# A change to a kernel

A Trainium2 kernel in Tile for eight cores. Each change is traced through the code before it is run; then its result is given, and at the end why.

## The reference

~~~python
import numpy as np
import jax
import jax.numpy as jnp
def _softmax(x, axis=-1):
    return jax.nn.softmax(x, axis=axis)
def _gelu(x):
    return jax.nn.gelu(x, approximate=True)
def _silu(x):
    return jax.nn.silu(x)
def _sigmoid(x):
    return jax.nn.sigmoid(x)
def _layernorm(x, axis=-1, eps=1e-05):
    m = jnp.mean(x, axis=axis, keepdims=True)
    v = jnp.var(x, axis=axis, keepdims=True)
    return (x - m) / jnp.sqrt(v + eps)
def _scatter_add(tgt, idx, src, axis=0):
    return tgt.at[idx].add(src)
def _segment_sum(src, seg, n):
    return jax.ops.segment_sum(src, seg, n)
kernel_name = 'mk_adaln_ffn_d1_seqx_r2_6b2e8a'
def setup_float32(seed: int=0):
    np.random.seed(seed)
    _w = jnp.asarray
    def _rec_inputs():
        import jax
        import jax.numpy as jnp
        _rk = jax.random.key(0)
        x = -0.000125 + 0.9999 * jax.random.normal(jax.random.fold_in(_rk, 1), (32, 128, 2048), jnp.float32)
        _lenS = 128 - jax.random.randint(jax.random.fold_in(_rk, 7), (32,), 0, max(1, 128 // 4) + 1, jnp.int32)
        _lenS2 = 128 - jax.random.randint(jax.random.fold_in(_rk, 8), (32,), 0, max(1, 128 // 4) + 1, jnp.int32)
        cond_128 = 0.0061147 + 1.02565 * jax.random.normal(jax.random.fold_in(_rk, 11), (32, 128), jnp.float32)
        return (x, cond_128)
    x, cond_128 = _rec_inputs()
    def _L0_cond_setup():
        import jax, jax.numpy as jnp
        import numpy as np
        K = 8
        T = 1.0
        D_EMBD = 128
        IN_C = 128
        OUT_C = 128
        BS = 32
        H = 2048
        HID = 128
        key = jax.random.key(0)
        ks = jax.random.split(key, 10)
        s = lambda fan_in: 1.0 / np.sqrt(fan_in)
        return {'x': jax.random.normal(ks[0], (BS, IN_C, H), dtype=jnp.float32), 'embedding': jax.random.normal(ks[1], (BS, D_EMBD), dtype=jnp.float32), 'W0': jax.random.normal(ks[2], (D_EMBD, HID), dtype=jnp.float32) * s(D_EMBD), 'b0': jnp.zeros((HID,), dtype=jnp.float32), 'W1': jax.random.normal(ks[3], (HID, HID), dtype=jnp.float32) * s(HID), 'b1': jnp.zeros((HID,), dtype=jnp.float32), 'W2': jax.random.normal(ks[4], (HID, K), dtype=jnp.float32) * s(HID), 'b2': jnp.zeros((K,), dtype=jnp.float32), 'weight': jax.random.normal(ks[5], (K, OUT_C, IN_C, 1), dtype=jnp.float32) * s(IN_C), 'bias_k': jax.random.normal(ks[6], (K, OUT_C), dtype=jnp.float32) * 0.1}
    _L0_cond_all = _L0_cond_setup()
    _L0_cond_in = {k: v for k, v in _L0_cond_all.items() if k in ('W0', 'b0', 'W1', 'b1', 'W2', 'b2', 'weight', 'bias_k')}
    del _L0_cond_all
    def _L0_ffn_setup():
        import jax, jax.numpy as jnp
        import numpy as np
        @jax.custom_vjp
        def ste_sign(w):
            return jnp.sign(w)
        def _ste_fwd(w):
            return (jnp.sign(w), w)
        def _ste_bwd(w, g):
            mask = ((w > -1) & (w < 1)).astype(g.dtype)
            return (g * mask,)
        ste_sign.defvjp(_ste_fwd, _ste_bwd)
        key = jax.random.key(0)
        k = jax.random.split(key, 6)
        B, S, H, O, E = (4, 1024, 2048, 2048, 8)
        return {'x': jax.random.normal(k[0], (B, S, H), dtype=jnp.float32), 'weight': jax.random.normal(k[1], (O, H), dtype=jnp.float32) * 0.02, 'bias': jax.random.normal(k[2], (O,), dtype=jnp.float32) * 0.02, 'gate_w': jax.random.normal(k[3], (E, H), dtype=jnp.float32) * 0.02, 'in_channel_scale': jax.random.normal(k[4], (E, H), dtype=jnp.float32), 'out_channel_scale': jax.random.normal(k[5], (E, O), dtype=jnp.float32)}
    _L0_ffn_all = _L0_ffn_setup()
    _L0_ffn_in = {k: v for k, v in _L0_ffn_all.items() if k in ('weight', 'bias', 'gate_w', 'in_channel_scale', 'out_channel_scale')}
    del _L0_ffn_all
    return {'x': x, 'cond_128': cond_128, 'L0_cond_W0': _L0_cond_in['W0'], 'L0_cond_b0': _L0_cond_in['b0'], 'L0_cond_W1': _L0_cond_in['W1'], 'L0_cond_b1': _L0_cond_in['b1'], 'L0_cond_W2': _L0_cond_in['W2'], 'L0_cond_b2': _L0_cond_in['b2'], 'L0_cond_weight': _L0_cond_in['weight'], 'L0_cond_bias_k': _L0_cond_in['bias_k'], 'L0_ffn_weight': _L0_ffn_in['weight'], 'L0_ffn_bias': _L0_ffn_in['bias'], 'L0_ffn_gate_w': _L0_ffn_in['gate_w'], 'L0_ffn_in_channel_scale': _L0_ffn_in['in_channel_scale'], 'L0_ffn_out_channel_scale': _L0_ffn_in['out_channel_scale']}
def reference_float32(x, cond_128, L0_cond_W0, L0_cond_b0, L0_cond_W1, L0_cond_b1, L0_cond_W2, L0_cond_b2, L0_cond_weight, L0_cond_bias_k, L0_ffn_weight, L0_ffn_bias, L0_ffn_gate_w, L0_ffn_in_channel_scale, L0_ffn_out_channel_scale):
    import jax
    import jax.numpy as jnp
    def _L0_cond_ref(x, embedding, W0, b0, W1, b1, W2, b2, weight, bias_k):
        import jax, jax.numpy as jnp
        import numpy as np
        K = 8
        T = 1.0
        D_EMBD = 128
        IN_C = 128
        OUT_C = 128
        BS = 32
        H = 2048
        HID = 128
        h = jax.nn.gelu(embedding @ W0 + b0, approximate=False)
        h = jax.nn.gelu(h @ W1 + b1, approximate=False)
        att = jax.nn.softmax((h @ W2 + b2) / T, axis=-1)
        agg_w = jnp.einsum('bk,koi->boi', att, weight[..., 0])
        agg_b = att @ bias_k
        out = jnp.einsum('boi,bih->boh', agg_w, x) + agg_b[:, :, None]
        return out
    def _L0_ffn_ref(x, weight, bias, gate_w, in_channel_scale, out_channel_scale):
        import jax, jax.numpy as jnp
        import numpy as np
        @jax.custom_vjp
        def ste_sign(w):
            return jnp.sign(w)
        def _ste_fwd(w):
            return (jnp.sign(w), w)
        def _ste_bwd(w, g):
            mask = ((w > -1) & (w < 1)).astype(g.dtype)
            return (g * mask,)
        ste_sign.defvjp(_ste_fwd, _ste_bwd)
        B, S, H = x.shape
        xf = x.reshape(-1, H)
        router_logits = xf @ gate_w.T
        routing = jax.nn.softmax(router_logits.astype(jnp.float32), axis=1).astype(x.dtype)
        in_scale = routing @ in_channel_scale
        out_scale = routing @ out_channel_scale
        wb = ste_sign(weight)
        out = xf * in_scale @ wb.T * out_scale + bias
        return out.reshape(B, S, -1)
    x = x + _L0_ffn_ref(_L0_cond_ref(x, cond_128, L0_cond_W0, L0_cond_b0, L0_cond_W1, L0_cond_b1, L0_cond_W2, L0_cond_b2, L0_cond_weight, L0_cond_bias_k), L0_ffn_weight, L0_ffn_bias, L0_ffn_gate_w, L0_ffn_in_channel_scale, L0_ffn_out_channel_scale)
    return x
_drawn_inputs = setup_float32
def setup_float32(seed=0):
    import zlib
    import numpy as np
    out = dict(_drawn_inputs(seed))
    spreads = {'L0_cond_b0': (0.0, 0.1), 'L0_cond_b1': (0.0, 0.1), 'L0_cond_b2': (0.0, 0.1)}
    factors = {'L0_ffn_bias': 6.988}
    for name, (base, spread) in spreads.items():
        noise = np.random.default_rng([zlib.crc32(name.encode()), seed]).standard_normal(out[name].shape)
        drawn = base * np.exp(spread * noise) if base else spread * noise
        out[name] = jnp.asarray(drawn.astype(out[name].dtype))
    for name, factor in factors.items():
        out[name] = (out[name] * factor).astype(out[name].dtype)
    return out
def setup_inputs():
    return {k: jnp.asarray(v).astype(jnp.bfloat16) for k, v in setup_float32(0).items()}
def reference(**inputs):
    out = reference_float32(**{k: v.astype(jnp.float32) for k, v in inputs.items()})
    return jax.tree.map(lambda v: v.astype(jnp.bfloat16), out)
~~~

## The kernel

This version passes the check below.

~~~python
import concourse.bass as bass
import concourse.tile as tile
from concourse import mybir
from concourse.masks import make_identity
from concourse.libnrt import PhysicalAddress
from concourse.kernels.custom_comms.operand import get_peer_info
from concourse.replica_groups import logical_to_physical_core_id
from contextlib import ExitStack
BF = mybir.dt.bfloat16
F32 = mybir.dt.float32
I8 = mybir.dt.int8
ACTF = mybir.ActivationFunctionType
ALU = mybir.AluOpType
AX = mybir.AxisListType
CORES = ("core_a", "core_b", "hbm")
def input_shard_spec():
    return {
        "x": (CORES, None, None),
        "cond_128": (CORES, None),
    }
def kernel(tc, ins, outs):
    nc = tc.nc
    out = outs[0].rearrange("b o h -> (b o) h")
    P = 128
    NB = 4
    H = 2048
    HC = H // P
    NJ = 4
    JW = 512
    SL = JW // 8
    E = 8
    NR = NJ * NB + 4
    NW = 8
    ND = 7
    G = 16
    HH = HC // 2
    x = ins["x"]
    W = ins["L0_ffn_weight"].rearrange("(j r q) h -> j r q h", j=NJ, r=8)
    ET = mybir.EngineType
    PE, POOL, ACT, DVE = ET.PE, ET.Pool, ET.Activation, ET.DVE
    with ExitStack() as ctx:
        const = ctx.enter_context(tc.tile_pool(name="const", bufs=1))
        work = ctx.enter_context(tc.tile_pool(name="work", bufs=2))
        ps_z = ctx.enter_context(tc.tile_pool(name="ps_z", bufs=2, space=bass.MemoryType.PSUM))
        ps_s = ctx.enter_context(tc.tile_pool(name="ps_s", bufs=2, space=bass.MemoryType.PSUM))
        ps_m = ctx.enter_context(tc.tile_pool(name="ps_m", bufs=4, space=bass.MemoryType.PSUM))
        recv = const.tile([P, NR - ND - NW - 1, 7, JW], BF, name="recv")
        rx = nc.dram_tensor("rx_rounds", [7, ND, P, JW], BF)
        wt = const.tile([P, NJ, 2, 8, HH * SL], BF, name="wt")
        wi = const.tile([P, NJ, 2, 8, HH * SL], I8, name="wi")
        wts = const.tile([P, NJ, HC, SL], I8, name="wts")
        T1 = wi[:, 0].rearrange("p h r f -> p (h r f)").bitcast(BF).rearrange("p (r f) -> p r f", r=8)
        T2 = wi[:, 1].rearrange("p h r f -> p (h r f)").bitcast(BF).rearrange("p (r f) -> p r f", r=8)
        T4 = wi[:, 2].rearrange("p h r f -> p (h r f)").bitcast(BF).rearrange("p (r f) -> p r f", r=8)
        cc = ctx.enter_context(tc.collective(replica_groups=[list(range(8))], sems=2 * NJ + NR + 1,
                                             shared_outs=[recv[:], rx[:], wt[:], wi[:]]))
        sched = ExitStack()
        sched.enter_context(tc.manual_schedule(engines={PE, POOL, ACT, DVE}))
        def ctile(shape, dt, name):
            return const.tile(shape, dt, name=name)
        def column(v):
            return v.rearrange("(d o) -> d o", o=1)
        embT = ctile([P, NB], BF, "embT")
        W0 = ctile([P, P], BF, "W0")
        W1 = ctile([P, P], BF, "W1")
        W2 = ctile([P, E], BF, "W2")
        b01 = ctile([P, 2], BF, "b01")
        b0f = ctile([P, 1], F32, "b0f")
        b1f = ctile([P, 1], F32, "b1f")
        zero = ctile([P, 1], F32, "zero")
        warm = ctile([P, 2], F32, "warm")
        b2Pf = ctile([P, 1], F32, "b2Pf")
        b2 = ctile([P, E], BF, "b2")
        wkP = ctile([P, E, P], BF, "wkP")
        bkP = ctile([P, P], BF, "bkP")
        wn = ctile([P, H], BF, "wn")
        xs = [ctile([P, H], BF, f"x{b}") for b in range(NB)]
        fb = ctile([P, H], BF, "fb")
        sc = ctile([P, H], BF, "sc")
        oc = ctile([P, JW], BF, "oc")
        ident = ctile([P, P], BF, "ident")
        ones = ctile([P, P], BF, "ones")
        scr = xs[3]
        nc.vector.memset(scr[:, 0:JW], 0.0)
        nc.vector.memset(zero[:], 0.0)
        nc.vector.memset(ones[:], 1.0 / G)
        nc.vector.memset(bkP[:], 0.0)
        nc.vector.memset(sc[:], 0.0)
        us = [ctile([P, HC, P], BF, f"yT{b}") for b in range(NB)]
        wnb = [wn[:], us[NB - 1][:].rearrange("p c t -> p (c t)")]
        def load_w(j, eng, pid):
            k = j % 2
            eng.dma_start(out=wnb[j // 2][k * SL:(k + 1) * SL, :],
                          in_=W[j, bass.ds(pid, 1), :, :].rearrange("r q h -> (r q) h"))
        def load_fb(c0, c1):
            nc.gpsimd.dma_start(out=fb[:, c0:c1], in_=ins["L0_ffn_bias"][c0:c1].rearrange("(o k) -> o k", o=1)
                                .broadcast_to([P, c1 - c0]))
        half = H // 2
        nc.sync.dma_start(out=embT[:], in_=ins["cond_128"].rearrange("b d -> d b"),
                          allow_slow_non_contiguous=True)
        nc.scalar.dma_start(out=W0[:], in_=ins["L0_cond_W0"][:, :])
        nc.sync.dma_start(out=b01[:, 0:1], in_=column(ins["L0_cond_b0"]), allow_slow_non_contiguous=True)
        nc.scalar.dma_start(out=W1[:], in_=ins["L0_cond_W1"][:, :])
        nc.scalar.activation(warm[:, 0:1], zero[:], ACTF.Gelu)
        nc.sync.dma_start(out=b01[:, 1:2], in_=column(ins["L0_cond_b1"]), allow_slow_non_contiguous=True)
        nc.scalar.dma_start(out=xs[0][:, 0:half], in_=x[0, :, 0:half])
        pid_s = nc.sync.partition_id()
        load_w(0, nc.sync, pid_s)
        nc.scalar.dma_start(out=wkP[:], in_=ins["L0_cond_weight"].rearrange("k (g e) i u -> (k g) e (i u)", e=E))
        nc.sync.dma_start(out=xs[0][:, half:H], in_=x[0, :, half:H])
        nc.sync.dma_start(out=xs[1][:], in_=x[1])
        nc.gpsimd.dma_start(out=W2[:], in_=ins["L0_cond_W2"][:, :])
        nc.gpsimd.dma_start(out=b2[:], in_=ins["L0_cond_b2"].rearrange("(o k) -> o k", o=1).broadcast_to([P, E]))
        make_identity(nc, ident[:])
        nc.gpsimd.dma_start(out=bkP[:].rearrange("(k g) o -> k g o", g=G)[:, 0, :], in_=ins["L0_cond_bias_k"][:, :])
        nc.gpsimd.dma_start(out=sc[96:96 + E, :], in_=ins["L0_ffn_gate_w"][:, :])
        nc.gpsimd.dma_start(out=sc[0:E, :], in_=ins["L0_ffn_in_channel_scale"][:, :])
        nc.gpsimd.dma_start(out=sc[32:32 + E, :], in_=ins["L0_ffn_in_channel_scale"][:, :])
        for j in range(NJ):
            nc.gpsimd.dma_start(out=oc[32 * j:32 * j + E, :], in_=ins["L0_ffn_out_channel_scale"][:, j * JW:(j + 1) * JW])
        rpad, rT = [], []
        for i in range(2):
            rpad.append(ctile([P, 4, 32], BF, f"rpad{i}"))
            nc.gpsimd.memset(rpad[i][:], 0.0)
        for b in range(NB):
            rT.append(ctile([P, P], BF, f"rT{b}"))
        ob = [ctile([P, 2 * JW], BF, f"ob{t}") for t in range(NB)]
        S1, S2 = (wn[:, k * HH * P:(k + 1) * HH * P].rearrange("p (c t) -> p c t", t=P) for k in range(2))
        S4 = ctile([P, HH, P], BF, "S4")[:]
        pid_p = nc.gpsimd.partition_id()
        nc.vector.tensor_copy(b0f[:], b01[:, 0:1])
        nc.vector.tensor_copy(b1f[:], b01[:, 1:2])
        mask = ctile([P, G], BF, "mask")
        maskf = ctile([P, G], F32, "maskf")
        nc.vector.reduce_sum(maskf[:], ident[:].rearrange("p (k g) -> p g k", g=G), axis=AX.X)
        nc.vector.tensor_copy(mask[:], maskf[:])
        b2k = ctile([P, E], F32, "b2k")
        nc.vector.reduce_sum(b2k[:], ident[:].rearrange("p (k g) -> p k g", g=G), axis=AX.X)
        nc.vector.tensor_tensor(b2k[:], b2k[:], b2[:], ALU.mult)
        nc.vector.reduce_sum(b2Pf[:], b2k[:], axis=AX.X)
        W2r = ctile([P, E, G], BF, "W2r")
        nc.vector.tensor_copy(W2r[:], W2[:].unsqueeze(2).broadcast_to([P, E, G]))
        wps = ps_z.tile([P, JW], F32, name="wps", tag="z")
        def warm_pe(n, cols=JW):
            for _ in range(n):
                nc.tensor.matmul(wps[:, 0:cols], scr[:, 0:P], scr[:, 0:cols], start=True, stop=True)
        def mtile(name):
            return ps_m.tile([P, 512], F32, name=name, tag="m")
        def stile(name, shape, dt):
            return ps_s.tile(shape, dt, name=name, tag="s")
        warm_pe(5)
        h1p = mtile("h1p")
        nc.tensor.matmul(h1p[:, 0:NB], W0[:], embT[:], start=True, stop=True)
        h1 = ctile([P, NB], BF, "h1")
        nc.scalar.activation(h1[:], h1p[:, 0:NB], ACTF.Gelu, bias=b0f[:, 0:1])
        warm_pe(1)
        h2p = mtile("h2p")
        nc.tensor.matmul(h2p[:, 0:NB], W1[:], h1[:], start=True, stop=True)
        h2 = ctile([P, NB], BF, "h2")
        nc.scalar.activation(h2[:], h2p[:, 0:NB], ACTF.Gelu, bias=b1f[:, 0:1])
        nc.scalar.activation(warm[:, 1:2], zero[:], ACTF.Exp)
        warm_pe(2)
        attp = mtile("attp")
        lgTp = mtile("lgTp")
        for b in range(NB):
            nc.tensor.matmul(attp[:, b * E:(b + 1) * E], h2[:, b:b + 1].broadcast_to([P, P]), W2[:],
                             start=True, stop=True)
        nc.tensor.matmul(lgTp[:, 0:NB], W2r[:].rearrange("p k g -> p (k g)"), h2[:], start=True, stop=True)
        lg = ctile([P, NB, E], F32, "lg")
        nc.vector.tensor_tensor(lg[:], attp[:, 0:NB * E].rearrange("p (b k) -> p b k", k=E),
                                b2[:].unsqueeze(1).broadcast_to([P, NB, E]), ALU.add)
        mx = ctile([P, NB], F32, "mx")
        nc.vector.reduce_max(mx[:], lg[:], axis=AX.X)
        lgT = ctile([P, NB], F32, "lgT")
        nc.vector.scalar_tensor_tensor(lgT[:], lgTp[:, 0:NB], b2Pf[:, 0:1], mx[:], op0=ALU.add, op1=ALU.subtract)
        exT = ctile([P, NB], BF, "exT")
        nc.scalar.activation(exT[:], lgT[:], ACTF.Exp)
        sel = ctile([P, NB, G], BF, "sel")
        nc.vector.tensor_tensor(sel[:], mask[:].unsqueeze(1).broadcast_to([P, NB, G]),
                                exT[:].unsqueeze(2).broadcast_to([P, NB, G]), ALU.mult)
        def transpose_w(j):
            k = j % 2
            wp = stile("wp", [P, HC, SL], BF)
            for c in range(HC):
                nc.tensor.transpose(wp[:, c, :], wnb[j // 2][k * SL:(k + 1) * SL, c * P:(c + 1) * P],
                                    ident[k * SL:(k + 1) * SL, k * SL:(k + 1) * SL])
            for hh in range(2):
                cs = slice(hh * HH, (hh + 1) * HH)
                nc.scalar.activation(wts[:, j, cs, :], wp[:, cs, :], ACTF.Sign)
        def transpose_w23(h8):
            wp = stile("wp", [P, 8, P], BF)
            for c8 in range(8):
                c = 8 * h8 + c8
                nc.tensor.transpose(wp[:, c8, :], wnb[1][:, c * P:(c + 1) * P], ident[:])
            for j in (2, 3):
                nc.scalar.activation(wts[:, j, 8 * h8:8 * h8 + 8, :], wp[:, :, (j - 2) * SL:(j - 1) * SL], ACTF.Sign)
        def gather_w(j, hh):
            sem = cc.sems[2 * j + hh]
            cc.remote_dma_broadcast_einops(wi[:, j, hh], wts[:, j, hh * HH:(hh + 1) * HH, :].rearrange("p c q -> p (c q)"),
                                           remote_sem=sem, repeat="R p f -> S p R f")
            cc.wait_inc(sem, 16, acquire=[wi[:, j, hh]])
        def conv(eng, j, *quarters):
            for k in quarters:
                f = slice((k % 2) * (HH * SL // 2), (k % 2 + 1) * (HH * SL // 2))
                (nc.scalar.copy if eng is nc.scalar else eng.tensor_copy)(wt[:, j, k // 2, :, f], wi[:, j, k // 2, :, f])
        warm_pe(3)
        smp = mtile("smp")
        nc.tensor.matmul(smp[:, 0:NB], ones[:], exT[:], start=True, stop=True)
        rs = ctile([P, NB], F32, "rs")
        nc.vector.reciprocal(rs[:], smp[:, 0:NB])
        awp = ps_z.tile([P, E, NB * G], F32, name="awp", tag="z")
        for e in range(E):
            nc.tensor.matmul(awp[:, e, :], wkP[:, e, :], sel[:].rearrange("p b g -> p (b g)"), start=True, stop=True)
        aws = [ctile([P, P], BF, f"aw{b}") for b in range(NB)]
        def agg_evac(b):
            nc.vector.tensor_scalar(aws[b][:].rearrange("p (g e) -> p e g", e=E),
                                    awp[:].rearrange("p e (b g) -> p e b g", g=G)[:, :, b, :],
                                    rs[:, b:b + 1], None, op0=ALU.mult)
        att = ctile([P, NB], BF, "att")
        nc.vector.tensor_tensor(att[:], exT[:], rs[:], ALU.mult)
        agg_evac(0)
        abp = mtile("abp")
        for b in range(NB):
            nc.tensor.matmul(abp[:, b * P:(b + 1) * P], att[:, b:b + 1].broadcast_to([P, P]), bkP[:],
                             start=True, stop=True)
        ab = ctile([P, NB, P], F32, "ab")
        nc.vector.tensor_copy(ab[:].rearrange("p b t -> p (b t)"), abp[:])
        agg_evac(1)
        transpose_w(0)
        gather_w(0, 0)
        gather_w(0, 1)
        load_w(1, nc.gpsimd, pid_p)
        nc.gpsimd.dma_start(out=xs[2][:], in_=x[2])
        load_fb(0, JW)
        load_w(2, nc.gpsimd, pid_p)
        load_w(3, nc.gpsimd, pid_p)
        conv(nc.gpsimd, 0, 0, 2)
        def gate_t():
            gTp = stile("gTp", [P, HC * E], BF)
            for c in range(HC):
                nc.tensor.transpose(gTp[:, c * E:(c + 1) * E], sc[96:96 + E, c * P:(c + 1) * P],
                                    ident[96:96 + E, 96:96 + E])
            nc.vector.tensor_copy(gT[:].rearrange("p c e -> p (c e)"), gTp[:])
        gT = ctile([P, HC, E], BF, "gT")
        def y_part(b, biased_from=2, qs=(0, 2, 1, 3)):
            yT = us[b]
            for q in qs:
                yp = mtile("yp")
                biased = q >= biased_from
                if biased:
                    nc.tensor.matmul(yp[:], att[:, b:b + 1].broadcast_to([P, P]),
                                     bkP[:].unsqueeze(1).broadcast_to([P, 4, P]),
                                     start=True, stop=False, skip_group_check=True)
                for c4 in range(4):
                    c = q * 4 + c4
                    nc.tensor.matmul(yp[:, c4 * P:(c4 + 1) * P], xs[b][:, c * P:(c + 1) * P], aws[b][:],
                                     start=not biased, stop=True, skip_group_check=True)
                dst = yT[:, q * 4:(q + 1) * 4, :]
                src = yp[:].rearrange("p (c t) -> p c t", t=P)
                if biased:
                    nc.scalar.copy(dst, src)
                else:
                    nc.vector.tensor_tensor(dst, src, ab[:, b, :].unsqueeze(1).broadcast_to([P, 4, P]), ALU.add)
        def route_part(b, split=False):
            yT = us[b]
            lp = stile("lp", [P, E], F32)
            order = [q * 4 + c4 for q in (0, 2, 1, 3) for c4 in range(4)]
            for n, c in enumerate(order):
                nc.tensor.matmul(lp[:], yT[:, c, :], gT[:, c, :], start=(n == 0), stop=(n == HC - 1))
            nm = work.tile([P, 1], F32, name="nm")
            nc.vector.tensor_reduce(nm[:], lp[:], axis=AX.X, op=ALU.max, negate=True)
            re = work.tile([P, E], F32, name="re")
            rsum = work.tile([P, 1], F32, name="rsum")
            nc.scalar.activation(re[:], lp[:], ACTF.Exp, bias=nm[:, 0:1], accum_out=rsum[:, 0:1])
            rrec = work.tile([P, 1], F32, name="rrec")
            def recip():
                nc.vector.reciprocal(rrec[:], rsum[:])
            def scale():
                nc.vector.tensor_scalar(rpad[b % 2][:, :, 0:E], re[:].unsqueeze(1).broadcast_to([P, 4, E]),
                                        rrec[:, 0:1], None, op0=ALU.mult)
            if split:
                return recip, scale
            recip()
            scale()
        def r_part(b):
            rTp = stile("rTp", [P, P], BF)
            nc.tensor.transpose(rTp[:], rpad[b % 2][:].rearrange("p a b -> p (a b)"), ident[:])
            nc.vector.tensor_copy(rT[b][:], rTp[:])
        def s_mm(b):
            sp = [mtile("sp") for _ in range(4)]
            for hf in range(2):
                for c4 in range(4):
                    for g in range(2):
                        c = hf * 8 + g * 4 + c4
                        nc.tensor.matmul(sp[hf * 2 + g][:, c4 * P:(c4 + 1) * P],
                                         sc[32 * g:32 * g + E, c * P:(c + 1) * P], rT[b][32 * g:32 * g + E, :],
                                         start=True, stop=True)
            return sp
        def u_mul(b, sp, q):
            cs = slice(4 * q, 4 * q + 4)
            nc.vector.tensor_tensor(us[b][:, cs, :], us[b][:, cs, :], sp[q][:].rearrange("p (c t) -> p c t", t=P),
                                    ALU.mult)
        def s_part(b):
            sp = s_mm(b)
            for q in range(4):
                u_mul(b, sp, q)
        def o_part(t, p):
            ops = [stile("op", [P, JW], F32) for _ in range(2)]
            for k in range(2):
                j = 2 * p + k
                nc.tensor.matmul(ops[k][:], rT[t][32 * j:32 * j + E, :], oc[32 * j:32 * j + E, :], start=True, stop=True)
            for k in range(2):
                nc.scalar.copy(ob[t][:, k * JW:(k + 1) * JW], ops[k][:])
        def oscale(t, cols):
            c0 = cols.start % (2 * JW)
            return ob[t][:, c0:c0 + cols.stop - cols.start]
        zst = []
        pending = []
        def evac():
            if not pending:
                return
            t, cols, zp, added = pending.pop(0)
            w = cols.stop - cols.start
            zo = xs[t][:, cols]
            if not added:
                nc.vector.tensor_tensor(zo, zo, fb[:, cols], ALU.add)
            zm = work.tile([P, JW], BF, name="zm")
            nc.vector.tensor_tensor(zm[:, 0:w], zp[:, 0:w], oscale(t, cols), ALU.mult)
            nc.vector.tensor_tensor(zo, zm[:, 0:w], zo, ALU.add)
            zst.append((t, cols, zo))
        def main(j, t, hooks=(), added=False, at=1, r0=0, r1=8):
            hooks = dict(hooks)
            w = (r1 - r0) * SL
            cols = slice(j * JW + r0 * SL, j * JW + r1 * SL)
            zp = ps_z.tile([P, 512], F32, name="zp", tag="z")
            wv = wt[:, j].rearrange("p h r (c q) -> p h c r q", q=SL)
            for k in range(4):
                for c in range(4 * k, 4 * k + 4):
                    nc.tensor.matmul(zp[:, 0:w].rearrange("p (r q) -> p r q", q=SL), us[t][:, c, :],
                                     wv[:, c // HH, c % HH, r0:r1], start=(c == 0), stop=(c == HC - 1))
                if k == at:
                    evac()
                for f, a in hooks.get(k, ()):
                    f(*a)
            if added:
                nc.vector.tensor_tensor(xs[t][:, cols], xs[t][:, cols], fb[:, cols], ALU.add)
            pending.append((t, cols, zp, added))
        def B(j, hh):
            return wt[:, j, hh]
        def sum_s(pair, part):
            A1, A2 = us[2 * pair], us[2 * pair + 1]
            lo, hi = slice(0, HH), slice(HH, HC)
            if part == 0:
                nc.vector.tensor_tensor(S1, A2[:, lo, :], A2[:, hi, :], ALU.add)
                nc.vector.tensor_tensor(S2, S1, A1[:, lo, :], ALU.subtract)
            else:
                nc.vector.tensor_tensor(S4, A1[:, hi, :], S2, ALU.subtract)
                nc.vector.tensor_tensor(A2[:, lo, :], A1[:, lo, :], A2[:, lo, :], ALU.subtract)
        def sum_t(p, which):
            jA, jB = 2 * p, 2 * p + 1
            o, a, b = {1: (T1, B(jB, 0), B(jA, 0)), 2: (T2, B(jB, 1), T1), 3: (B(jB, 0), B(jB, 1), B(jB, 0)),
                       4: (T4, B(jA, 1), T2)}[which]
            for h in range(2):
                r = slice(4 * h, 4 * h + 4)
                nc.vector.tensor_tensor(o[:, r], a[:, r], b[:, r], ALU.subtract)
        def add_bias(t, p):
            cols = slice(2 * p * JW, (2 * p + 2) * JW)
            nc.vector.tensor_tensor(xs[t][:, cols], xs[t][:, cols], fb[:, cols], ALU.add)
        def finish(t, cols, zin):
            w = cols.stop - cols.start
            zo = xs[t][:, cols]
            zm = work.tile([P, JW], BF, name="zm")
            nc.vector.tensor_tensor(zm[:, 0:w], zin, oscale(t, cols), ALU.mult)
            nc.vector.tensor_tensor(zo, zm[:, 0:w], zo, ALU.add)
            zst.append((t, cols, zo))
        def wino(pair, p, hooks=(), r0=0, r1=8):
            hooks = dict(hooks)
            ta, tb, jA, jB = 2 * pair, 2 * pair + 1, 2 * p, 2 * p + 1
            w = (r1 - r0) * SL
            colA = slice(jA * JW + r0 * SL, jA * JW + r1 * SL)
            colB = slice(jB * JW + r0 * SL, jB * JW + r1 * SL)
            X = ps_z.tile([P, 512], F32, name="zx", tag="z")
            Y, Z = mtile("zy"), mtile("zz")
            lo, hi = slice(0, HH), slice(HH, HC)
            P1 = work.tile([P, JW], F32, name="P1", bufs=1)
            U2 = work.tile([P, JW], F32, name="U2", bufs=1)
            U3 = work.tile([P, JW], F32, name="U3", bufs=1)
            ZF = work.tile([P, JW], F32, name="ZF", bufs=1)
            def add(o, i0, i1):
                nc.vector.tensor_tensor(o[:, 0:w], i0[:, 0:w], i1[:, 0:w], ALU.add)
            products = [(X, us[ta][:, lo], B(jA, 0)), (Y, S2, T2), (X, us[ta][:, hi], B(jA, 1)), (Z, S1, T1),
                        (Y, us[tb][:, lo], B(jB, 0)), (Z, S4, B(jB, 1)), (Y, us[tb][:, hi], T4)]
            for n, (acc, a, bm) in enumerate(products):
                bv = bm.rearrange("p r (c q) -> p c r q", q=SL)
                for c in range(HH):
                    nc.tensor.matmul(acc[:, 0:w].rearrange("p (r q) -> p r q", q=SL), a[:, c, :], bv[:, c, r0:r1],
                                     start=(n in (0, 1, 3) and c == 0), stop=(c == HH - 1), skip_group_check=True)
                if n == 0:
                    nc.scalar.copy(P1[:, 0:w], X[:, 0:w])
                elif n == 1:
                    add(U2, Y, P1)
                elif n == 2:
                    finish(ta, colA, X[:, 0:w])
                elif n == 4:
                    add(U3, Y, P1)
                    add(ZF, Z, U3)
                    finish(tb, colB, ZF[:, 0:w])
                elif n == 5:
                    add(ZF, Z, U2)
                    finish(ta, colB, ZF[:, 0:w])
                elif n == 6:
                    add(ZF, Y, P1)
                    finish(tb, colA, ZF[:, 0:w])
                for f, args in hooks.get(n, ()):
                    f(*args)
        gate_t()
        y_part(0)
        agg_evac(2)
        agg_evac(3)
        route_part(0)
        y_part(1, 0, (0, 1))
        warm_pe(1)
        r_part(0)
        s_part(0)
        warm_pe(3)
        conv(nc.scalar, 0, 1, 3)
        main(0, 0, {0: [(y_part, (1, 4, (2,)))], 1: [(y_part, (1, 4, (3,))), (transpose_w, (1,))],
                    2: [(route_part, (1,)), (y_part, (2, 2, (0, 2))), (r_part, (1,)), (y_part, (2, 2, (1, 3))),
                        (s_part, (1,)), (o_part, (0, 0))]})
        gather_w(1, 0)
        gather_w(1, 1)
        nc.gpsimd.dma_start(out=xs[3][:], in_=x[3])
        load_fb(JW, H)
        transpose_w23(0)
        gather_w(2, 0)
        gather_w(3, 0)
        conv(nc.gpsimd, 1, 0, 1)
        main(0, 1, {0: [(route_part, (2,))], 1: [(transpose_w23, (1,)), (r_part, (2,))], 2: [(s_part, (2,)), (o_part, (1, 0))]}, at=0)
        gather_w(2, 1)
        gather_w(3, 1)
        conv(nc.vector, 1, 2, 3)
        conv(nc.gpsimd, 2, 0, 1)
        main(0, 2, {0: [(y_part, (3, 4, (0, 1)))], 1: [(y_part, (3, 2, (2, 3)))], 3: [(route_part, (3,))]})
        main(1, 0, {0: [(r_part, (3,))], 1: [(s_part, (3,)), (o_part, (2, 0))]}, at=2)
        conv(nc.scalar, 2, 2, 3)
        main(1, 1, {0: [(o_part, (3, 0))]})
        main(0, 3)
        conv(nc.scalar, 3, 0, 1, 2, 3)
        main(1, 2, {0: [(sum_s, (0, 0))], 1: [(add_bias, (0, 1)), (add_bias, (1, 1))], 3: [(sum_s, (0, 1))]}, at=0)
        main(1, 3, {0: [(o_part, (0, 1)), (sum_t, (1, 1))], 2: [(sum_t, (1, 2)), (o_part, (1, 1))], 3: [(add_bias, (2, 1)), (add_bias, (3, 1))]}, at=0)
        sum_t(1, 3)
        evac()
        wino(0, 1, {0: [(sum_t, (1, 4))], 3: [(o_part, (2, 1))], 4: [(sum_s, (1, 0))], 5: [(o_part, (3, 1)), (sum_s, (1, 1))]})
        wino(1, 1, r0=0, r1=4)
        wino(1, 1, r0=4, r1=8)
        sched.close()
        for arm in tc.SwitchCoreId([mybir.EngineType.Pool, mybir.EngineType.SP], n=128):
            me = arm.logical % 8
            base = arm.logical - me
            free = cc.sems[2 * NJ + NR]
            at = lambda r: PhysicalAddress.from_phys(
                logical_to_physical_core_id(base + r, arm.node_id_4), node_id=arm.node_id_4)
            old = wt[:, 0:2].rearrange("p j h r f -> p (j h r f)")
            start, w0 = NR - NW, 7 * JW // 2
            spare = wi[:, 3].rearrange("p h r f -> p (h r f)").bitcast(BF)
            def land(r, w):
                if r < ND:
                    return rx[:, r, :, 0:w]
                if r < start - 1:
                    return recv[:, r - ND, :, 0:w].rearrange("p s f -> s p f")
                if r == start - 1:
                    return spare[:, 0:7 * w].rearrange("p (s f) -> s p f", s=7)
                k = (r - start) * w0
                return old[:, k:k + 7 * w].rearrange("p (s f) -> s p f", s=7)
            if me != 0:
                peer = get_peer_info(arm.pa, at(0))
                for r, (t, cols, zo) in enumerate(zst):
                    if r == start - 1:
                        back = get_peer_info(at(0), arm.pa).peer_dma_mask.bit_count()
                        cc.wait_inc(free, back, block_collective=True)
                    cc.remote_dma(land(r, cols.stop - cols.start)[me - 1], zo, remote_sem=cc.sems[2 * NJ + r],
                                  pid=peer.peer_pid, routing_id=peer.peer_routing_id,
                                  dma_engine_mask=peer.peer_dma_mask)
            else:
                cc.wait_entry_barrier(synchronizes=[recv[:], rx[:]])
                for s in range(1, 8):
                    peer = get_peer_info(arm.pa, at(s))
                    cc.remote_sem_update(free, pid=peer.peer_pid, routing_id=peer.peer_routing_id,
                                         dma_engine_mask=peer.peer_dma_mask, release=[wt[:, 0:2], wi[:, 3]])
                arm_order = ExitStack()
                arm_order.enter_context(tc.manual_schedule(engines={ET.SP}))
                tot = sum(get_peer_info(at(s), arm.pa).peer_dma_mask.bit_count() for s in range(1, 8))
                for r, (t, cols, zo) in enumerate(zst):
                    nc.sync.dma_start(out=out[t * P:(t + 1) * P, cols], in_=zo)
                    o4 = out.rearrange("(s t p) h -> s t p h", s=8, p=P)[1:8, t, :, cols]
                    src = land(r, cols.stop - cols.start)
                    cc.wait_inc(cc.sems[2 * NJ + r], tot, acquire=[src])
                    if r < ND:
                        nc.sync.dma_start(out=o4, in_=src)
                    else:
                        nc.sync.dma_start(out=o4.rearrange("s p h -> p s h"), in_=src.rearrange("s p h -> p s h"))
                arm_order.close()
~~~

## The check

Each version is built for the chip and then run in the instruction-level simulator with its race detector on. The run must end, and the outputs must be finite and agree with the reference within bounds. A version can fail by a data race, a semaphore race, a deadlock, NaN or inf, wrong values, a read of memory that it has not written, or a refusal by the build. The simulator fills memory that was never written with NaN and refuses most reads of bytes that still belong to an earlier tile. Tile gives a tile its slot at its first write; tiles of one tag take their slots in the order in which the code first writes them, while other ready work may be reordered; a deadlock over slots is found when the kernel is built.

## Change 1, to the kernel above

~~~diff
--- before.py
+++ after.py
@@ -388,29 +388,30 @@
             ZF = work.tile([P, JW], F32, name="ZF", bufs=1)
             def add(o, i0, i1):
                 nc.vector.tensor_tensor(o[:, 0:w], i0[:, 0:w], i1[:, 0:w], ALU.add)
-            products = [(X, us[ta][:, lo], B(jA, 0)), (Y, S2, T2), (X, us[ta][:, hi], B(jA, 1)), (Z, S1, T1),
-                        (Y, us[tb][:, lo], B(jB, 0)), (Z, S4, B(jB, 1)), (Y, us[tb][:, hi], T4)]
+            products = [(X, us[ta][:, lo], B(jA, 0)), (Y, S2, T2), (X, us[ta][:, hi], B(jA, 1)),
+                        (Y, us[tb][:, lo], B(jB, 0)), (Z, S1, T1), (Y, us[tb][:, hi], T4), (Z, S4, B(jB, 1))]
             for n, (acc, a, bm) in enumerate(products):
                 bv = bm.rearrange("p r (c q) -> p c r q", q=SL)
                 for c in range(HH):
                     nc.tensor.matmul(acc[:, 0:w].rearrange("p (r q) -> p r q", q=SL), a[:, c, :], bv[:, c, r0:r1],
-                                     start=(n in (0, 1, 3) and c == 0), stop=(c == HH - 1), skip_group_check=True)
+                                     start=(n in (0, 1, 4) and c == 0), stop=(c == HH - 1), skip_group_check=True)
                 if n == 0:
                     nc.scalar.copy(P1[:, 0:w], X[:, 0:w])
                 elif n == 1:
                     add(U2, Y, P1)
                 elif n == 2:
                     finish(ta, colA, X[:, 0:w])
+                elif n == 3:
+                    add(U3, Y, P1)
                 elif n == 4:
-                    add(U3, Y, P1)
                     add(ZF, Z, U3)
                     finish(tb, colB, ZF[:, 0:w])
                 elif n == 5:
+                    add(ZF, Y, P1)
+                    finish(tb, colA, ZF[:, 0:w])
+                elif n == 6:
                     add(ZF, Z, U2)
                     finish(ta, colB, ZF[:, 0:w])
-                elif n == 6:
-                    add(ZF, Y, P1)
-                    finish(tb, colA, ZF[:, 0:w])
                 for f, args in hooks.get(n, ()):
                     f(*args)
         gate_t()
@@ -440,17 +441,17 @@
         gather_w(3, 1)
         conv(nc.vector, 1, 2, 3)
         conv(nc.gpsimd, 2, 0, 1)
-        main(0, 2, {0: [(y_part, (3, 4, (0, 1)))], 1: [(y_part, (3, 2, (2, 3)))], 3: [(route_part, (3,))]})
-        main(1, 0, {0: [(r_part, (3,))], 1: [(s_part, (3,)), (o_part, (2, 0))]}, at=2)
+        main(0, 2, {0: [(y_part, (3, 4, (0, 1)))], 1: [(y_part, (3, 2, (2, 3))), (conv, (nc.scalar, 3, 0))],
+                    3: [(route_part, (3,)), (o_part, (2, 0))]})
+        conv(nc.scalar, 3, 1)
+        main(1, 0, {1: [(r_part, (3,))]}, at=0)
         conv(nc.scalar, 2, 2, 3)
-        main(1, 1, {0: [(o_part, (3, 0))]})
-        main(0, 3)
-        conv(nc.scalar, 3, 0, 1, 2, 3)
-        main(1, 2, {0: [(sum_s, (0, 0))], 1: [(add_bias, (0, 1)), (add_bias, (1, 1))], 3: [(sum_s, (0, 1))]}, at=0)
-        main(1, 3, {0: [(o_part, (0, 1)), (sum_t, (1, 1))], 2: [(sum_t, (1, 2)), (o_part, (1, 1))], 3: [(add_bias, (2, 1)), (add_bias, (3, 1))]}, at=0)
-        sum_t(1, 3)
+        main(1, 1, {0: [(s_part, (3,)), (o_part, (3, 0)), (conv, (nc.scalar, 3, 2, 3))]}, at=2)
+        main(0, 3, {2: [(sum_t, (1, 1))]}, at=0)
+        main(1, 2, {0: [(sum_s, (0, 0))], 1: [(add_bias, (0, 1)), (add_bias, (1, 1))], 2: [(sum_t, (1, 2))], 3: [(sum_s, (0, 1))]}, at=0)
+        main(1, 3, {0: [(o_part, (0, 1)), (sum_t, (1, 3))], 2: [(sum_t, (1, 4)), (o_part, (1, 1))]}, at=0)
         evac()
-        wino(0, 1, {0: [(sum_t, (1, 4))], 3: [(o_part, (2, 1))], 4: [(sum_s, (1, 0))], 5: [(o_part, (3, 1)), (sum_s, (1, 1))]})
+        wino(0, 1, {1: [(add_bias, (2, 1))], 3: [(o_part, (2, 1)), (add_bias, (3, 1))], 4: [(sum_s, (1, 0))], 5: [(o_part, (3, 1)), (sum_s, (1, 1))]})
         wino(1, 1, r0=0, r1=4)
         wino(1, 1, r0=4, r1=8)
         sched.close()
~~~

### Trace

Step 1. The hunks, in order.
- `products` in `wino` is permuted. Old n=3 (Z, S1, T1) becomes n=4, old n=4 (Y, us[tb] lo) becomes n=3, old n=5 (Z, S4, B(jB,1)) becomes n=6, and old n=6 (Y, us[tb] hi, T4) becomes n=5. This touches Y and Z in tag "m"; X in tag "z" keeps its products at n=0 and n=2.
- The `start` set becomes (0, 1, 4), and the reads at n=3 to 6 (U3, ZF, `finish`) are renumbered.
- `main(0, 2)` gains `conv(nc.scalar, 3, 0)` and `o_part(2, 0)`; `conv(nc.scalar, 3, 1)` follows it.
- `main(1, 0)` keeps only `r_part(3)`, with at=0. `main(1, 1)` gains `s_part(3)` and conv 3 quarters 2, 3, with at=2. `main(0, 3)` gains `sum_t(1,1)`, with at=0.
- `sum_t(1,2)` moves to `main(1,2)`; `sum_t(1,3)` and `sum_t(1,4)` move to `main(1,3)`.
- `add_bias(2,1)` and `add_bias(3,1)` move into the hooks of `wino(0,1)`. Its `sum_s` hooks stay at 4 and 5.

Step 2. PSUM accumulation under the new order. X is started at n=0, read into P1, accumulated at n=2, then finished. Y is started at n=1, gives U2 = Y + P1, accumulates at n=3, gives U3 = Y + P1, accumulates at n=5, then ZF = Y + P1. Z is started at n=4 (c == 0), read with U3, accumulated at n=6 and read with U2. Per the Trainium skill's PSUM page, a start clears the bits of its whole bank on the quadrants it writes, so two groups open at once in one bank and quadrant must not both start. X, Y and Z are each [P, 512] F32, 2 KiB, one bank apiece, and (0, 1, 4) names exactly the first product of each. The accumulators are sound.

Step 3. Are the four results the same sums? tb/colB is S1·T1 + Y(two products) + P1, old at n=4 and new at n=4. tb/colA is Y(three products) + P1, old at n=6 and new at n=5. ta/colB is S1·T1 + S4·B(jB,1) + U2, old at n=5 and new at n=6. The algebra is equal, provided each operand still holds its value when its product runs. P1, U2, U3 and ZF remain one tile each per call, and ACT (P1) and DVE (U2, U3, ZF) take them in code order, so `bufs=1` meets no new cycle.

Step 4. Weight operands: does any `sum_t` now come too early? `main(j, t)` takes j first, so `main(0, 3)`, `main(1, 2)` and `main(1, 3)` read only wt[:,0] or wt[:,1]. The in-place `sum_t(1,3)`, writing B(3,0), harms no main.
- T1 in `main(0,3)` reads B(3,0), B(2,0). Quarters 0 and 1 of j=3 have k // 2 = 0 and are converted around `main(0,2)`; quarters 0 and 1 of j=2 are on Pool earlier.
- T2 in `main(1,2)` reads B(3,1) from quarters 2, 3 in `main(1,1)`, and T1.
- sum 3 follows T1's read of the old B(3,0).
- T4 lands in wi[:,2] and reads B(2,1) and T2; `conv(nc.scalar, 2, 2, 3)` precedes `main(1,1)`.
T1 and T2 overlay wi[:,0] and wi[:,1], whose convs are all earlier in code. Every read finds its writer.

Step 5. Could the earlier conv of j=3 wait on something behind it? Quarters 0 and 1 need wi[:,3,0], filled by `gather_w(3, 0)`, which is issued before `main(0, 1)` from wts written by `transpose_w23(0)`. Those Sign activations precede on ACT on every core. Half 1 comes from `transpose_w23(1)` in `main(0,1)` and `gather_w(3, 1)` after it. No wait points forward.

Step 6. Routing and scale moves. `o_part(2, 0)` reads rT[2], written by `r_part(2)` in `main(0,1)`. `main(1,0)` at=0 evacuates (0,2) with ob[2], now written. `r_part(3)` follows `route_part(3)`; `s_part(3)` follows `r_part(3)`, and the first matmul on us[3] after it is `main(0,3)`. ob[3] is written in `main(1,1)` and first used when (0,3) is evacuated in `main(1,2)`. For the overwrites, `o_part(0,1)` in `main(1,3)` comes after (1,0) was evacuated at k=2 of `main(1,1)`; `o_part(1,1)` comes after (1,1) was evacuated in `main(0,3)`; `o_part(2,1)` and `o_part(3,1)` follow the evacuations of (1,2) and (1,3).

Step 7. Slots. Tag "z" has 2. The zp of `main(0,3)` needs that of (1,0), released by the evac at k=2 of `main(1,1)`, earlier in code. Tag "s" at hook 3 of `main(0,2)` takes lp, op, op: the second op waits for the ACT Exp reading lp, which is ahead of the op copies on ACT and needs only DVE's nm. No cycle. Tag "m" takes four sp in `main(1,1)` after the yp tiles have been read.

Step 8. `add_bias(2,1)` and `add_bias(3,1)` at hooks 1 and 3 of `wino(0,1)` touch columns 1024 to 2047 of xs[2] and xs[3]. `wino(0,1)` finishes only tiles 0 and 1; tiles 2 and 3 are finished in the later calls. The order holds.

Step 9. Activation operands: is each of S1, S2, S4 still pair 0's when its product runs in `wino(0,1)`? They are single buffers used by both pairs. The loop issues product n, then its readers, then `for f, args in hooks.get(n, ())`.
- n=1: S2 (pair 0) is read.
- n=4: S1 (pair 0) is read; then hook 4 calls `sum_s(1, 0)`, rewriting S1 and S2 from us[2], us[3]. Neither is read again by pair 0.
- n=5: us[1] hi with T4 is read; then hook 5 calls `sum_s(1, 1)`, whose first line is `nc.vector.tensor_tensor(S4, A1[:, hi, :], S2, ALU.subtract)` with A1 = us[2] and the pair 1 S2. S4 now holds pair 1's value.
- n=6: `(Z, S4, B(jB, 1))` issues its eight matmuls and reads S4 after that write in code.
In the old order S4 was read at n=5, ahead of hook 5. Now the overwrite comes first.

Step 10. Is this a race instead? Tile orders accesses in traced order. The DVE write to S4 precedes the PE read in the code, so the read becomes a dependency on that write and the matmuls wait. Nothing is unordered or unwritten; the value is simply pair 1's, and finite. It is the same on every core and every schedule.

Step 11. Extent. At n=6, `add(ZF, Z, U2)` and `finish(ta, colB, ...)` write tile 0, columns 1536 to 2047. The S4·B product there is a sum over 1024 sign weights with activations from two other batch items, so its error is as large as the product itself. It affects 512 of 2048 columns of one tile in four, on all cores: one sixteenth of the output. The later winos read S4 as pair 1's, which is right for them.

Step 12. Rounds: zst still gets 8 + 4 + 4 + 4 = 20 entries. The swap of rounds 10 and 11 carries its own (t, cols, zo) on both sides, and both are 512 wide. Round 11 in `spare` needs 7·512 = 3584 of 4096 elements. The landing is unaffected.

Step 13. Weighing. One certain fault was found: `sum_s(1, 1)` at hook 5 replaces S4 before product 6 of `wino(0, 1)` uses it. No deadlock, race or build refusal was found ahead of it. The forecast is a run that ends with finite outputs, wrong in tile 0, columns 1536 to 2047.

Verdict before the run: it gives wrong values (chance of passing: 3 in 100).

### Result

The version gave wrong values.

~~~text
AssertionError: relative error 4.818634e-01 > 2e-2
assert 0.48186341599484667 < 0.02
~~~

## Trying a fix

Step 9 found this fault: product 6 of `wino(0, 1)` reads `S4` after hook 5 ran `sum_s(1, 1)`. The relative error of 0.4819 against the bound 0.02 fits step 11's extent: tile 0, columns 1536 to 2047, finite and wrong. The repair must keep pair 0's `S4` through product 6.

~~~diff
--- before.py
+++ after.py
@@ -452,5 +452,5 @@
         main(1, 3, {0: [(o_part, (0, 1)), (sum_t, (1, 3))], 2: [(sum_t, (1, 4)), (o_part, (1, 1))]}, at=0)
         evac()
-        wino(0, 1, {1: [(add_bias, (2, 1))], 3: [(o_part, (2, 1)), (add_bias, (3, 1))], 4: [(sum_s, (1, 0))], 5: [(o_part, (3, 1)), (sum_s, (1, 1))]})
+        wino(0, 1, {1: [(add_bias, (2, 1))], 3: [(o_part, (2, 1)), (add_bias, (3, 1))], 4: [(sum_s, (1, 0))], 5: [(o_part, (3, 1))], 6: [(sum_s, (1, 1))]})
         wino(1, 1, r0=0, r1=4)
         wino(1, 1, r0=4, r1=8)
~~~

Hook 6 runs after the matmuls on `S4`, so its overwrite waits for their read. `S1` and `S2` are already last read at products 4 and 1. Pair 1's `S4` and `us[3]` are still written before `wino(1, 1)` starts. No tile, slot, semaphore or round is added. The remaining risk is a second fault among the moved convs and sums that the wrong values hid; none shows in the code. Chance of passing: 93 in 100.

The patched version passed the check.

The pass confirms that `sum_s(1, 1)` at hook 5 was the fault: moving that call alone to hook 6 cures it, and all other hunks of the change stay. The patched version was not run on a chip. A second `S4` tile for pair 1, used by `sum_s(1, 1)` and by both calls of `wino(1, 1)`, would be another mend, at 2 KiB more per partition (not run). No moved hunk was tested alone.

## Why change 1 failed

The deciding rule comes from the code and from step 10: a dependency follows the traced order, so a write traced before a read supplies that read, and the wrong value brings no race report. In the first kernel the `S4` product was n=5, and hooks run after their product, so the same hook 5 was safe. A chip would be harmed too, since the program itself orders the wrong operand (not run).

The trace in hindsight. The forecast was right. Step 9 decided it by running the loop in the order product, readers, hooks; step 10 correctly turned the suspected race into ordered wrong data, and step 11's one sixteenth recounts as 512 of 2048 columns in one of four tiles. Step 12 names only the swap of rounds 10 and 11. The new product order also swaps rounds 14 and 15, and 18 and 19, in the two calls of `wino(1, 1)`. Both rounds of each of these pairs are 256 columns wide and carry their own `(t, cols, zo)`, so its conclusion about the landing stands.

The patched version passes with the permuted PSUM groups, the earlier `sum_t` calls, the moved `o_part` and `add_bias` hooks, and the swaps of rounds 10 and 11, 14 and 15, and 18 and 19 all unchanged, so together they bring no failure in the check. The trace named no second fault, and no step leaned on left-out lines.

To carry over. When products in a loop are reordered while hooks stay keyed to loop indices, list for each single buffer that a hook overwrites the last index that must still read its old value, and check that the hook's index is not smaller.
